# A change to a kernel

A Trainium2 kernel in raw Bass. Each change is traced through the code before it is run; then its result is given, and at the end why.

## The kernel

This version passes the check below. Parts that the changes do not touch are left out, as marked.

~~~python
from contextlib import ExitStack
import numpy as np
import concourse.bass as bass
from concourse import mybir
ALU = mybir.AluOpType
ACT = mybir.ActivationFunctionType
F32 = mybir.dt.float32
F32R = mybir.dt.float32r
BF16 = mybir.dt.bfloat16
I32 = mybir.dt.int32
U32 = mybir.dt.uint32
AX = mybir.AxisListType.X
P = 128
BATCH, SEQ, DIM = 4, 512, 512
T = BATCH * SEQ
TILES = T // P
KT = DIM // P
SEQ_T = SEQ // P
# ... lines 19 to 22 left out
FT = (INTER + P - 1) // P
# ... lines 24 to 32 left out
EXPERTS, CHOSEN, CAP, FE = 64, 8, 256, 256
FET = FE // P
HALVES = CAP // P
# ... lines 36 to 38 left out
def need(eng, sem, n):
    if isinstance(n, int) and n <= 0:
        return
    eng.wait_ge(sem, n)
def stand(eng):
    eng.nop(nofuse=True)
class Chain:
    def __init__(self, eng, sem, base=0):
        self.eng, self.sem, self.base, self.n = eng, sem, base, 0
    def add(self, ins):
        ins.then_inc(self.sem, 1)
        self.n += 1
        return self.n
    def now(self):
        self.eng.wait_ge(self.sem, self.base + self.n)
    def link(self, ins):
        self.add(ins)
        self.now()
def scoped(nc, stack):
    def sb(name, shape, dt=F32):
        return stack.enter_context(nc.sbuf_tensor(name, shape, dt))
    def banks(name, n):
        return [stack.enter_context(nc.psum_tensor(f"{name}{i}", [P, 512], F32)) for i in range(n)]
    def sem(name):
        return stack.enter_context(nc.semaphore(name))
    return sb, banks, sem
def split_product(pe, out, a_parts, b_parts, start, stop, before_low=None):
    (a_hi, a_lo), (b_hi, b_lo) = a_parts, b_parts
    pe.matmul(out, a_hi, b_hi, start=start, stop=False)
    pe.matmul(out, a_lo, b_hi, start=False, stop=False)
    if before_low is not None:
        before_low()
    return pe.matmul(out, a_hi, b_lo, start=False, stop=stop)
# ... lines 72 to 81 left out
def phase_prepare(nc, a, x_sb, xT, kvT, kv, ident, g):
    with ExitStack() as stack:
        sb, banks, sem = scoped(nc, stack)
        GROUP = HEADS // BATCH
# ... lines 86 to 95 left out
        stats = sb("stats1", [P, TILES, 6])
        mv = sb("mv1", [P, TILES, 2])
        ve = sb("ve1", [P, TILES])
        half = sb("half1", [P, SEQ_T])
        rstd = sb("rstd1", [P, TILES])
        xn = sb("xn1", [P, 4, DIM])
        ps = banks("prep", 8)
# ... lines 103 to 134 left out
        block = stack.enter_context(nc.Block())
# ... lines 136 to 165 left out
        def _(pool):
            pool.memset(half[:, :], -0.5).then_inc(s_half, 1)
            pool.wait_ge(s_half, 1)
            for b in range(BATCH):
                pool.wait_ge(s_var, b + 1)
                lo = b * SEQ_T
                pool.tensor_tensor(rstd[:, lo:lo + SEQ_T], ve[:, lo:lo + SEQ_T], half[:, :], ALU.pow)\
                    .then_inc(s_rstd, 1)
# ... lines 174 to 245 left out
        def _(dve):
# ... lines 247 to 261 left out
            for b in range(BATCH):
# ... lines 263 to 265 left out
                ins = dve.tensor_tensor(tmp[:, r, H:], tok[:, r, 0:H], stab[:, :, H:], ALU.mult)
# ... lines 267 to 287 left out
            ch.add(dve.tensor_tensor(g["mix"][:, 0:1], g["tmp"][:, 1:2], g["th"][:, 1:2], ALU.mult))
            ch.link(dve.tensor_tensor(g["tmp"][:, 2:3], g["tmp"][:, 0:1], g["th"][:, 1:2], ALU.mult))
            ch.add(dve.tensor_scalar(g["mix"][:, 1:2], g["tmp"][:, 2:3], 0.25, None, ALU.mult))
def phase_attention(nc, a, x_sb, xT, kvT, kv, ident, g):
    with ExitStack() as stack:
        sb, banks, sem = scoped(nc, stack)
# ... lines 294 to 307 left out
        nmax = sb("nmax", [P, 2, SEQ_T])
# ... lines 309 to 313 left out
        kept = sb("kept", [P, SEQ])
        top8 = sb("top8", [P, 8])
# ... lines 316 to 331 left out
        block = stack.enter_context(nc.Block())
        TOPK_OPS = 2 * ROUNDS + 2
# ... lines 334 to 337 left out
        def loop(eng, body):
            body(0)
            with eng.Fori(1, HEADS - 1) as i:
                body(i)
            body(HEADS - 1)
# ... lines 343 to 366 left out
            def body(h):
                weights(h)
# ... lines 369 to 422 left out
            def exps(u, b, js):
                for j in js:
                    act.wait_ge(s["max_done"], u * 4 + j + 1)
                    if j == 0:
                        need(act, s["t_full"], u * 4 - 4)
                    act.activation(attn[:, b % 2, j, :], ps_s[j % 2][:, :], ACT.Exp, bias=nmax[:, b % 2, j:j + 1],
                                   accum_out=esum[:, b % 2, j:j + 1]).then_inc(s["exp_done"], 1)
# ... lines 430 to 594 left out
        def _(dve):
            def rope_ab(u, r):
                dve.wait_ge(s["ab_full"], u * 2 + r + 1)
                need(dve, s["ab_add"], u * 2)
                for t, tab in (((0, 0), (3, QT + 1)), ((1, QT), (2, 1)))[r]:
                    ins = dve.tensor_tensor(prod[:, t, :], ps_r[r][:, :], rot[:, tab, :], ALU.mult)
                ins.then_inc(s["a_mul" if r == 0 else "b_mul"], 1)
            def rope_c(u):
                need(dve, s["c_add"], u)
                for t in range(2):
                    dve.wait_ge(s["cc_full"], u * 2 + t + 1)
                    ins = dve.tensor_tensor(prod[:, 4 + t, :], ps_r[t][:, :], rot[:, 2 + QT * t, :], ALU.mult)
# ... lines 607 to 623 left out
            def topk(h, n):
                base = h * TOPK_OPS
# ... lines 626 to 670 left out
            def body(h):
                for b in range(BATCH):
                    u = h * 4 + b
                    first = isinstance(h, int) and u == 0
                    last = isinstance(h, int) and u == UNITS - 1
# ... lines 676 to 692 left out
                        add_out(u - 1, (b - 1) % 4, (0, 1, 2))
                    if not last:
                        rope_c(u + 1)
                    if not first:
                        add_out(u - 1, (b - 1) % 4, (3,))
# ... lines 698 to 704 stand in the diff
        xT = sb("xT2", [P, 2, KT, SEQ], F32R)
# ... lines 706 to 712 stand in the diff
        stats = sb("stats2", [P, SEQ_T, 6])
        mv = sb("mv2", [P, SEQ_T, 2])
# ... lines 715 to 728 stand in the diff
            body(0)
            with eng.Fori(1, BATCH - 1) as b:
                body(b)
            body(BATCH - 1)
        def last(b):
            return isinstance(b, int) and b == BATCH - 1
        @block.sync
        def _(sp):
# ... lines 737 to 748 stand in the diff
            def gate_up(b, f):
                n = b * FT + f
# ... lines 751 to 761 stand in the diff
                n = b * FT + f
                pe.wait_ge(s["h_lo"], n + 1)
                pe.wait_ge(s["d_lo"], n + 1)
                if f == 0:
                    need(pe, s["o_add"], b * SEQ_T)
                for j in range(SEQ_T):
                    q = slice(j * P, (j + 1) * P)
# ... lines 769 to 786 stand in the diff
                n = b * FT + f
                i = [f in tiles for tiles in w_group].index(True)
                act.wait_ge(s_w[i], 16 * len(w_group[i]))
                need(act, s["u_full"], n if f == 0 else n - 1)
                act.activation(gu[:, f % 2, 0, :], lw[:, f, 0:GU_W], ACT.Copy).then_inc(s["gu_hi"], 1)
            def high_d(b, f):
                n = b * FT + f
                need(act, s["down"], n if f == 0 else n - 1)
                act.activation(dn[:, f % 2, 0, :], lw[:, f, GU_W:], ACT.Copy).then_inc(s["d_hi"], 1)
            def evac_x(b):
                for j in range(SEQ_T):
                    act.wait_ge(s["xt_full"], b * SEQ_T + j + 1)
                    act.activation(xT[:, 0, :, j * P:(j + 1) * P],
                                   ps_x[j][:, :].rearrange("p (k c) -> p k c", k=KT), ACT.Copy)\
                        .then_inc(s["xt_evac"], 1)
# ... lines 802 to 827 stand in the diff
                pool.wait_ge(s["var"], b + 1)
                pool.tensor_tensor(rstd[:, :], ve[:, :], half[:, :], ALU.pow).then_inc(s["rstd"], 1)
            def low_parts(b, f):
                n = b * FT + f
                pool.wait_ge(s["gu_hi"], n + 1)
                pool.tensor_tensor(gu[:, f % 2, 1, :], lw[:, f, 0:GU_W], gu[:, f % 2, 0, :], ALU.subtract)\
                    .then_inc(s["gu_lo"], 1)
# ... lines 835 to 853 stand in the diff
                return x_sb[:, bass.ds(b * SEQ_T + j, 1), :].rearrange("p o d -> p (o d)")
            def variance(b):
                ch = Chain(dve, s["ch"], b * STATS)
                norm_stats(dve, ch, [x_tile(b, j) for j in range(SEQ_T)], stats, mv, ve).then_inc(s["var"], 1)
# ... lines 858 to 863 stand in the diff
            def low_x(b):
                for j in range(SEQ_T):
                    dve.wait_ge(s["xt_evac"], b * SEQ_T + j + 1)
                    part = slice(j * P, (j + 1) * P)
                    dve.tensor_tensor(xT[:, 1, :, part], ps_x[j][:, :].rearrange("p (k c) -> p k c", k=KT),
                                      xT[:, 0, :, part], ALU.subtract).then_inc(s["x_lo"], 1)
# ... lines 870 to 1059 stand in the diff
                        ch.add(dve.max(top8[:, j, :], logit[:, j, :]))
                    ch.now()
                    dve.tensor_scalar(nmax[:, :], top8[:, :, 0], -1.0, None, ALU.mult).then_inc(s["nmax"], 1)
                    for j in range(SEQ_T):
                        ch.add(dve.match_replace(rest[:, j, :], top8[:, j, :], logit[:, j, :], LOWEST))
# ... lines 1065 to 1081 stand in the diff
                        ch.add(dve.scalar_tensor_tensor(w[:, j, :], prob[:, j, :], rden[:, j:j + 1], valid[:, j, :],
# ... lines 1083 to 1093 stand in the diff
        GROUP = 4
        raw = {w: sb("raw_" + w, [P, 2, KT * FE]) for w in "gud"}
        cut = {w: sb("cut_" + w, [P, 2, 2, KT * FE], F32R) for w in "gud"}
        slots = sb("slots", [P, CAP])
        slotsb = sb("slotsb", [P, CAP], BF16)
# ... lines 1099 to 1111 left out
        th = sb("th_e", [P, FET * CAP])
        u = sb("u_e", [P, FET * CAP])
        hT = sb("hT_e", [P, FET * CAP])
        hcut = sb("hcut", [P, 2, FET * CAP], F32R)
        y = sb("y_e", [P, 2, HALVES, DIM])
        ps_tab, ps_g, ps_u = banks("ps_tgu", 3)
        ps_x = banks("ps_xg", 2)
# ... lines 1119 to 1121 left out
        s = {n: sem("e_" + n) for n in """const slots cur_made pick_made tab_full tab_read ch tabled xt_full xt_evac
            gu_full tanh_done u_made h_made y_full y_evac scat out g_hi g_lo u_hi u_lo d_hi d_lo h_hi h_lo x_lo""".split()}
        block = stack.enter_context(nc.Block())
        def loop(eng, body):
            body(0)
            with eng.Fori(1, EXPERTS // GROUP - 1) as i:
                body(i)
            body(EXPERTS // GROUP - 1)
        def last_group(i):
            return isinstance(i, int) and i > 0
# ... lines 1132 to 1134 left out
        def _(sp):
            def body(i):
                for q in range(GROUP):
                    e, k = i * GROUP + q, q % 2
                    one = bass.ds(e, 1)
                    for w, name, n in (("g", "w_gate", KT), ("u", "w_up", KT), ("d", "w_down", FET)):
                        need(sp, s[w + "_hi"], e - 1)
                        need(sp, s[w + "_lo"], e - 1)
                        sp.dma_start(raw[w][:, k, :].rearrange("p (k f) -> p k f", k=n),
                                     a[name][one, :, :].rearrange("o (k p) f -> p (o k) f", p=P)).then_inc(s_w[k], 16)
# ... lines 1145 to 1149 left out
        def _(pool):
# ... lines 1151 to 1189 left out
            def body(i):
                for q in range(GROUP):
                    if not (isinstance(i, int) and i == 0 and q == 0):
                        scatter(i, q, 1)
                    if not (last_group(i) and q == GROUP - 1):
                        low_part("g", i, q, 1)
                        low_part("u", i, q, 1)
                    if not (last_group(i) and q >= GROUP - 2):
                        gather(i, q, 2)
# ... lines 1199 to 1201 left out
        def _(pe):
            def tabulate(i, q, ahead):
# ... lines 1204 to 1206 left out
                for n in range(HALVES):
                    for t in range(TILES):
                        mm = pe.matmul(ps_tab[:, n * 6:(n + 1) * 6], pick[:, k, t, n * P:(n + 1) * P],
# ... lines 1210 to 1254 left out
            def body(i):
                for q in range(GROUP):
                    gate_up(i, q)
                    if not (last_group(i) and q >= GROUP - 2):
                        tabulate(i, q, 2)
                    if not (last_group(i) and q == GROUP - 1):
                        turn(i, q, 1)
                    down(i, q)
            loop(pe, body)
        @block.scalar
        def _(act):
# ... lines 1266 to 1279 left out
            def body(i):
# ... lines 1281 to 1303 left out
        def _(dve):
# ... lines 1305 to 1308 left out
                dve.tensor_copy(cur[:, k, :], r["place"][:, :, one].rearrange("p t o -> p (t o)"))\
                    .then_inc(s["cur_made"], 1)
                dve.tensor_copy(vals[:, k, :, 0:3], r["parts"][:, :, :, one].rearrange("p t c o -> p t (c o)"))\
# ... lines 1312 to 1316 left out
            PER = 5
            def make_table(i, q, ahead):
# ... lines 1319 to 1340 left out
            def low_part_x(i, q, ahead):
                e = i * GROUP + q + ahead
                dve.wait_ge(s["xt_evac"], e * 2 + 2)
                for n in range(HALVES):
                    half = slice(n * P, (n + 1) * P)
                    ins = dve.tensor_tensor(xgT[:, 1, :, half], ps_x[n][:, :].rearrange("p (k c) -> p k c", k=KT),
                                            xgT[:, 0, :, half], ALU.subtract)
                ins.then_inc(s["x_lo"], 1)
            dve.wait_ge(s["const"], 8)
# ... lines 1350 to 1358 left out
            def body(i):
                for q in range(GROUP):
                    e = i * GROUP + q
                    dve.wait_ge(s["tanh_done"], e + 1)
                    dve.scalar_tensor_tensor(u[:, :], th[:, :], 1.0, ps_g[:, :], ALU.add, ALU.mult)\
                        .then_inc(s["u_made"], 1)
                    dve.wait_ge(s["gu_full"], e * 2 + 2)
# ... lines 1366 to 1378 stand in the diff
def build(nc, a, out):
    with ExitStack() as stack:
        def sb(name, shape, dt=F32):
            return stack.enter_context(nc.sbuf_tensor(name, shape, dt))
        ident = sb("ident", [P, P])
        g = {"raw": sb("g_raw", [P, 5]), "th": sb("g_th", [P, 5]), "tmp": sb("g_tmp", [P, 3]),
             "mix": sb("g_mix", [P, 2]), "lut": sb("g_lut", [P, LUT])}
        with nc.semaphore("s_ident") as s_ident, nc.Block() as block:
            @block.gpsimd
            def _(pool):
                pool.memset(ident[:, :], 0.0).then_inc(s_ident, 1)
                pool.wait_ge(s_ident, 1)
                pool.affine_select(out=ident[:, :], in_=ident[:, :], compare_op=ALU.not_equal, fill=1.0, base=0,
                                   pattern=[[-1, P]], channel_multiplier=1).then_inc(s_ident, 1)
        with nc.sbuf_tensor("x_sb", [P, TILES, DIM], F32) as x_sb:
            with nc.sbuf_tensor("xT", [P, KT, T], F32) as xT:
# ... lines 1395 to 1405 stand in the diff
    f = np.arange(length, dtype=np.float32)[:, None] * inv[None, :]
    return np.repeat(np.sin(f), 2, axis=-1), np.repeat(np.cos(f), 2, axis=-1)
def tables():
    half = D_CQ // 2
    sin, cos = rope(SEQ, D_CQ)
    sign = np.where(np.arange(D_CQ) < half, -1.0, 1.0).astype(np.float32)
    cols = latent_columns()
# ... lines 1413 to 1417 left out
def latent_columns():
    half = D_CQ // 2
    a, rest = np.arange(P), np.arange(P, half)
    return [a, a + half, np.concatenate([rest, rest + half]), np.concatenate([rest + half, rest])]
def kernel(**inputs):
# ... lines 1423 to 1425 left out
    cols = latent_columns()
    pad = lambda m: np.concatenate([m, np.full((FT * P - INTER, m.shape[1]), LUT, m.dtype)])
    by_tile = lambda m: pad(m).reshape(FT, P, KT, P).transpose(3, 0, 2, 1).reshape(P, FT, KT * P)
    down = pad(v["L0_ffn_down_idx"].T).reshape(FT, P, DIM).transpose(1, 0, 2)
# ... lines 1430 to 1459 left out
~~~

## The check

Each version is built for the chip and then run in the instruction-level simulator with its race detector on. The run must end, and the outputs must be finite and agree with the reference within bounds. A version can fail by a data race, a semaphore race, a deadlock, NaN or inf, wrong values, a read of memory that it has not written, or a refusal by the build. The simulator fills memory that was never written with NaN and refuses most reads of bytes that still belong to an earlier tile.

## Change 1, to the kernel above

~~~diff
--- before.py
+++ after.py
@@ -698,7 +698,7 @@
             loop(dve, body)
             low_part(ctx, ps_t[1], "ctx", UNITS - 1)
             add_out(UNITS - 1, 3, range(4))
-def phase_swiglu(nc, a, x_sb, ident, g):
+def phase_swiglu_mix(nc, a, x_sb, ident, g, r):
     with ExitStack() as stack:
         sb, banks, sem = scoped(nc, stack)
         lw = sb("lw", [P, FT, F_W])
@@ -706,7 +706,7 @@
         gu = sb("gu", [P, 2, 2, GU_W], F32R)
         dn = sb("dn", [P, 2, 2, DIM], F32R)
         hcut = sb("hcut2", [P, 2, 2, SEQ], F32R)
-        th = sb("th2", [P, 2, SEQ])
+        th = sb("th2", [P, SEQ])
         u = sb("u2", [P, SEQ])
         h = sb("h2", [P, SEQ])
         xn = sb("xn2", [P, SEQ_T, DIM])
@@ -715,14 +715,43 @@
         ve = sb("ve2", [P, SEQ_T])
         half = sb("half2", [P, SEQ_T])
         rstd = sb("rstd2", [P, SEQ_T])
-        ps_g = banks("ps_g", 2)
-        ps_u = banks("ps_u", 2)
+        kept = sb("kept_m", [P, SEQ_T, SEQ])
+        stats3 = sb("stats3", [P, SEQ_T, 6])
+        mv3 = sb("mv3", [P, SEQ_T, 2])
+        ve3 = sb("ve3", [P, SEQ_T])
+        rstd3 = sb("rstd3", [P, SEQ_T])
+        scl = sb("scl", [P, SEQ_T])
+        shift = sb("shift", [P, SEQ_T])
+        xnT = sb("xnT", [P, SEQ_T, DIM])
+        gw = sb("gw", [P, KT, EXPERTS])
+        logit = sb("logit", [P, SEQ_T, EXPERTS])
+        rest = sb("rest", [P, SEQ_T, EXPERTS])
+        top8 = sb("rtop8", [P, SEQ_T, 8])
+        nmax = sb("rnmax", [P, SEQ_T])
+        prob = sb("prob", [P, SEQ_T, EXPERTS])
+        psum_e = sb("psum_e", [P, SEQ_T])
+        rden = sb("rden", [P, SEQ_T])
+        sel = sb("sel", [P, SEQ_T, EXPERTS])
+        selb = sb("selb", [P, SEQ_T, EXPERTS], BF16)
+        valid = sb("valid", [P, SEQ_T, EXPERTS])
+        taken = sb("taken", [P, EXPERTS])
+        takenb = sb("takenb", [P, EXPERTS], BF16)
+        count = sb("count", [P, EXPERTS])
+        posp = sb("posp", [P, SEQ_T, EXPERTS])
+        w = sb("rw", [P, SEQ_T, EXPERTS])
+        before = sb("before", [P, P], BF16)
+        ones = sb("ones", [P, P], BF16)
+        zeros = sb("zeros", [P, DIM])
+        ps_g, ps_u = banks("ps_gu", 2)
         ps_o = banks("ps_o", SEQ_T)
-        ps_x = (ps_g[1], ps_u[1], ps_g[0], ps_u[0])
+        ps_m = banks("ps_m", 2)
+        ps_x = (ps_m[0], ps_m[1], ps_g, ps_u)
         w_group = (range(0, 1), range(1, 2), range(2, 5), range(5, FT))
         s_w = [sem(f"f_w{i}") for i in range(len(w_group))]
         s = {n: sem("f_" + n) for n in """half ch var rstd xn_made xt_full xt_evac x_lo gu_hi gu_lo d_hi d_lo
-            g_full u_full tanh_done u_made h_made h_hi h_lo down o_add""".split()}
+            g_full u_full tanh_done u_made h_made h_hi h_lo down o_add
+            kept_in gw_in const a_full a_used m_var m_rstd m_ch x_new m_xn xn_out acc_out m_xt_full m_xt_evac
+            l_full nmax prob_done selb_made p_full routed""".split()}
         block = stack.enter_context(nc.Block())
         STATS = 2 * SEQ_T
         def loop(eng, body):
@@ -737,12 +766,28 @@
             for i, tiles in enumerate(w_group):
                 for f in tiles:
                     sp.dma_start(lw[:, f, :], a["lutw"][:, f * F_W:(f + 1) * F_W]).then_inc(s_w[i], 16)
+            sp.dma_start(gw[:, :, :], a["gw"]).then_inc(s["gw_in"], 16)
+            sp.wait_ge(s["const"], 4)
+            for k in range(HALVES):
+                sp.dma_start(a["acc"][T + k * P:T + (k + 1) * P, :], zeros[:, :]).then_inc(s["acc_out"], 16)
+            for m in range(BATCH):
+                need(sp, s["x_new"], m * SEQ_T)
+                sp.dma_start(kept[:, :, :], a["kept"][m * SEQ_T:(m + 1) * SEQ_T].rearrange("i p n -> p i n"))\
+                    .then_inc(s["kept_in"], 16)
+                rows = slice(m * SEQ, (m + 1) * SEQ)
+                sp.wait_ge(s["x_new"], (m + 1) * SEQ_T)
+                sp.dma_start(a["acc"][rows].rearrange("(i p) d -> p i d", p=P), x_sb[:, m * SEQ_T:(m + 1) * SEQ_T, :])\
+                    .then_inc(s["acc_out"], 16)
+                sp.wait_ge(s["m_xn"], (m + 1) * SEQ_T)
+                sp.dma_start(a["xn"][rows].rearrange("(i p) d -> p i d", p=P), xn[:, :, :]).then_inc(s["xn_out"], 16)
+            sp.wait_ge(s["acc_out"], 16 * (HALVES + BATCH))
+            sp.wait_ge(s["xn_out"], 16 * BATCH)
         @block.tensor
         def _(pe):
             def turn(b, js):
                 for j in js:
                     pe.wait_ge(s["xn_made"], b * SEQ_T + j + 1)
-                    need(pe, s["h_made"], b * FT - (1 if j < 2 else 0))
+                    need(pe, s["routed"] if j < 2 else s["h_made"], b - 1 if j < 2 else b * FT)
                     for k in range(KT):
                         tr = pe.transpose(ps_x[j][:, k * P:(k + 1) * P], xn[:, j, k * P:(k + 1) * P], ident[:, :])
                     tr.then_inc(s["xt_full"], 1)
@@ -751,11 +796,11 @@
                 if f == 0:
                     pe.wait_ge(s["x_lo"], b * SEQ_T + SEQ_T)
                 pe.wait_ge(s["gu_lo"], n + 1)
-                need(pe, s["h_made"], n if f == 0 else n - 1)
-                for m, (ps, full) in enumerate(((ps_g, "g_full"), (ps_u, "u_full"))):
+                for m, (ps, full, used) in enumerate(((ps_g, "g_full", "u_made"), (ps_u, "u_full", "h_made"))):
+                    need(pe, s[used], n)
                     for k in range(KT):
                         cols = slice((m * KT + k) * P, (m * KT + k + 1) * P)
-                        mm = split_product(pe, ps[f % 2][:, :], (gu[:, f % 2, 0, cols], gu[:, f % 2, 1, cols]),
+                        mm = split_product(pe, ps[:, :], (gu[:, f % 2, 0, cols], gu[:, f % 2, 1, cols]),
                                            (xT[:, 0, k, :], xT[:, 1, k, :]), k == 0, k == KT - 1)
                     mm.then_inc(s[full], 1)
             def down(b, f):
@@ -769,18 +814,72 @@
                     mm = split_product(pe, ps_o[j][:, :], (hcut[:, f % 2, 0, q], hcut[:, f % 2, 1, q]),
                                        (dn[:, f % 2, 0, :], dn[:, f % 2, 1, :]), f == 0, f == FT - 1)
                 mm.then_inc(s["down"], 1)
+            def turn_kept(m, js):
+                pe.wait_ge(s["kept_in"], m * 16 + 16)
+                for j in js:
+                    if j >= 2:
+                        pe.wait_ge(s["a_used"], m * SEQ_T + j - 1)
+                    for k in range(SEQ_T):
+                        tr = pe.transpose(ps_m[j % 2][:, k * P:(k + 1) * P], kept[:, k, j * P:(j + 1) * P], ident[:, :])
+                    tr.then_inc(s["a_full"], 1)
+            def turn_mixed(m, js):
+                for j in js:
+                    pe.wait_ge(s["m_xn"], m * SEQ_T + j + 1)
+                    if j < 2:
+                        pe.wait_ge(s["a_used"], m * SEQ_T + j + 3)
+                    else:
+                        pe.wait_ge(s["m_xt_evac"], m * SEQ_T + j - 1)
+                    for k in range(KT):
+                        tr = pe.transpose(ps_m[j % 2][:, k * P:(k + 1) * P], xn[:, j, k * P:(k + 1) * P], ident[:, :])
+                    tr.then_inc(s["m_xt_full"], 1)
+            def logits(m):
+                pe.wait_ge(s["m_xt_evac"], m * SEQ_T + SEQ_T)
+                for j in range(SEQ_T):
+                    for k in range(KT):
+                        mm = pe.matmul(ps_m[0][:, j * EXPERTS:(j + 1) * EXPERTS], xnT[:, j, k * P:(k + 1) * P],
+                                       gw[:, k, :], start=(k == 0), stop=(k == KT - 1))
+                mm.then_inc(s["l_full"], 1)
+            def places(m):
+                pe.wait_ge(s["selb_made"], m + 1)
+                for j in range(SEQ_T):
+                    out = ps_m[1][:, j * EXPERTS:(j + 1) * EXPERTS]
+                    pe.matmul(out, before[:, :], selb[:, j, :], start=True, stop=False)
+                    for k in range(j):
+                        pe.matmul(out, ones[:, :], selb[:, k, :], start=False, stop=False)
+                    mm = pe.matmul(out, ones[:, :], takenb[:, :], start=False, stop=True)
+                mm.then_inc(s["p_full"], 1)
             turn(0, range(SEQ_T))
+            pe.wait_ge(s["gw_in"], 16)
+            pe.wait_ge(s["const"], 5)
             def body(b):
+                mix = not (isinstance(b, int) and b == 0)
                 for f in range(FT):
                     gate_up(b, f)
+                    if mix and f == 1:
+                        turn_kept(b - 1, (0, 1))
+                    if mix and f == 7:
+                        turn_mixed(b - 1, (0, 1))
+                    if mix and f == 8:
+                        logits(b - 1)
+                    if mix and f == 9:
+                        places(b - 1)
                     if f == FT - 1 and not last(b):
                         turn(b + 1, (0, 1))
                     if f > 0:
                         down(b, f - 1)
+                    if mix and f == 3:
+                        turn_kept(b - 1, (2, 3))
+                    if mix and f == 7:
+                        turn_mixed(b - 1, (2, 3))
                 if not last(b):
                     turn(b + 1, (2, 3))
                 down(b, FT - 1)
             loop(pe, body)
+            m = BATCH - 1
+            turn_kept(m, range(SEQ_T))
+            turn_mixed(m, range(SEQ_T))
+            logits(m)
+            places(m)
         @block.scalar
         def _(act):
             def high_gu(b, f):
@@ -802,26 +901,44 @@
             high_gu(0, 0)
             high_d(0, 0)
             evac_x(0)
+            def evac_mixed(m, js):
+                for j in js:
+                    act.wait_ge(s["m_xt_full"], m * SEQ_T + j + 1)
+                    act.activation(xnT[:, j, :], ps_m[j % 2][:, :], ACT.Copy).then_inc(s["m_xt_evac"], 1)
+            def exps(m):
+                act.wait_ge(s["nmax"], m + 1)
+                for j in range(SEQ_T):
+                    act.activation(prob[:, j, :], logit[:, j, :], ACT.Exp, bias=nmax[:, j:j + 1],
+                                   accum_out=psum_e[:, j:j + 1]).then_inc(s["prob_done"], 1)
             def body(b):
+                mix = not (isinstance(b, int) and b == 0)
                 for f in range(FT):
                     n = b * FT + f
+                    if mix and f == 9:
+                        exps(b - 1)
                     if f < FT - 1:
                         high_gu(b, f + 1)
                     act.wait_ge(s["g_full"], n + 1)
-                    need(act, s["u_made"], n if f == 0 else n - 1)
-                    act.activation(th[:, f % 2, :], ps_g[f % 2][:, :], ACT.Tanh, scale=0.5)\
+                    need(act, s["u_made"], n)
+                    act.activation(th[:, :], ps_g[:, :], ACT.Tanh, scale=0.5)\
                         .then_inc(s["tanh_done"], 1)
                     if f == FT - 1 and not last(b):
                         high_gu(b + 1, 0)
                     act.wait_ge(s["h_made"], n + 1)
                     need(act, s["down"], n if f == 0 else n - 1)
                     act.activation(hcut[:, f % 2, 0, :], h[:, :], ACT.Copy).then_inc(s["h_hi"], 1)
+                    if mix and f == 7:
+                        evac_mixed(b - 1, (0, 1))
                     if f < FT - 1:
                         high_d(b, f + 1)
+                    if mix and f == 7:
+                        evac_mixed(b - 1, (2, 3))
                 if not last(b):
                     evac_x(b + 1)
                     high_d(b + 1, 0)
             loop(act, body)
+            evac_mixed(BATCH - 1, range(SEQ_T))
+            exps(BATCH - 1)
         @block.gpsimd
         def _(pool):
             def inverse_root(b):
@@ -835,19 +952,36 @@
                 pool.wait_ge(s["d_hi"], n + 1)
                 pool.tensor_tensor(dn[:, f % 2, 1, :], lw[:, f, GU_W:], dn[:, f % 2, 0, :], ALU.subtract)\
                     .then_inc(s["d_lo"], 1)
+            def inverse_root_mixed(n):
+                pool.wait_ge(s["m_var"], n + 1)
+                pool.tensor_tensor(rstd3[:, :], ve3[:, :], half[:, :], ALU.pow).then_inc(s["m_rstd"], 1)
             pool.memset(half[:, :], -0.5).then_inc(s["half"], 1)
             pool.wait_ge(s["half"], 1)
             inverse_root(0)
             low_parts(0, 0)
+            pool.memset(zeros[:, :], 0.0).then_inc(s["const"], 1)
+            pool.memset(ones[:, :], 1.0).then_inc(s["const"], 1)
+            pool.memset(takenb[:, :], 0.0).then_inc(s["const"], 1)
+            pool.memset(taken[:, :], 0.0).then_inc(s["const"], 1)
+            pool.wait_ge(s["const"], 4)
+            pool.affine_select(out=before[:, :], in_=ones[:, :], compare_op=ALU.is_gt, fill=0.0, base=0,
+                               pattern=[[1, P]], channel_multiplier=-1).then_inc(s["const"], 1)
             def body(b):
+                mix = not (isinstance(b, int) and b == 0)
                 for f in range(FT):
                     if f < FT - 1:
                         low_parts(b, f + 1)
-                    if f == 3 and not last(b):
+                    if mix and f == 0:
+                        inverse_root_mixed(b * 2 - 2)
+                    if mix and f == 5:
+                        inverse_root_mixed(b * 2 - 1)
+                    if f == 7 and not last(b):
                         inverse_root(b + 1)
                 if not last(b):
                     low_parts(b + 1, 0)
             loop(pool, body)
+            inverse_root_mixed(BATCH * 2 - 2)
+            inverse_root_mixed(BATCH * 2 - 1)
         @block.vector
         def _(dve):
             def x_tile(b, j):
@@ -858,6 +992,8 @@
                 assert ch.n == STATS
             def normed(b):
                 dve.wait_ge(s["rstd"], b + 1)
+                need(dve, s["xn_out"], b * 16 - 16)
+                need(dve, s["m_xt_full"], b * SEQ_T - SEQ_T)
                 for j in range(SEQ_T):
                     dve.tensor_scalar(xn[:, j, :], x_tile(b, j), mv[:, j, 0:1], rstd[:, j:j + 1],
                                       ALU.subtract, ALU.mult).then_inc(s["xn_made"], 1)
@@ -870,190 +1006,63 @@
             variance(0)
             normed(0)
             low_x(0)
-            def body(b):
-                for f in range(FT):
-                    n = b * FT + f
-                    dve.wait_ge(s["tanh_done"], n + 1)
-                    dve.scalar_tensor_tensor(u[:, :], th[:, f % 2, :], 1.0, ps_g[f % 2][:, :], ALU.add, ALU.mult)\
-                        .then_inc(s["u_made"], 1)
-                    dve.wait_ge(s["u_full"], n + 1)
-                    dve.wait_ge(s["u_made"], n + 1)
-                    dve.scalar_tensor_tensor(h[:, :], u[:, :], 0.5, ps_u[f % 2][:, :], ALU.mult, ALU.mult)\
-                        .then_inc(s["h_made"], 1)
-                    dve.wait_ge(s["h_hi"], n + 1)
-                    dve.tensor_tensor(hcut[:, f % 2, 1, :], h[:, :], hcut[:, f % 2, 0, :], ALU.subtract)\
-                        .then_inc(s["h_lo"], 1)
-                    if f == 2 and not last(b):
-                        variance(b + 1)
-                    if f == 5 and not last(b):
-                        normed(b + 1)
-                if not last(b):
-                    low_x(b + 1)
-                dve.wait_ge(s["down"], b * FT + FT)
-                for j in range(SEQ_T):
-                    dve.scalar_tensor_tensor(x_tile(b, j), ps_o[j][:, :], g["th"][:, 2:3], x_tile(b, j),
-                                             ALU.mult, ALU.add).then_inc(s["o_add"], 1)
-            loop(dve, body)
-def phase_mix_route(nc, a, x_sb, ident, g, r):
-    with ExitStack() as stack:
-        sb, banks, sem = scoped(nc, stack)
-        kept = sb("kept_m", [P, 2, SEQ_T, SEQ])
-        stats = sb("stats", [P, SEQ_T, 6])
-        mv = sb("mv", [P, SEQ_T, 2])
-        ve = sb("ve", [P, SEQ_T])
-        half = sb("half", [P, SEQ_T])
-        rstd = sb("rstd", [P, SEQ_T])
-        scl = sb("scl", [P, SEQ_T])
-        shift = sb("shift", [P, SEQ_T])
-        xn = sb("xn", [P, SEQ_T, DIM])
-        xnT = sb("xnT", [P, SEQ_T, DIM])
-        gw = sb("gw", [P, KT, EXPERTS])
-        logit = sb("logit", [P, SEQ_T, EXPERTS])
-        rest = sb("rest", [P, SEQ_T, EXPERTS])
-        top8 = sb("rtop8", [P, SEQ_T, 8])
-        nmax = sb("rnmax", [P, SEQ_T])
-        prob = sb("prob", [P, SEQ_T, EXPERTS])
-        psum_e = sb("psum_e", [P, SEQ_T])
-        rden = sb("rden", [P, SEQ_T])
-        sel = sb("sel", [P, SEQ_T, EXPERTS])
-        selb = sb("selb", [P, SEQ_T, EXPERTS], BF16)
-        valid = sb("valid", [P, SEQ_T, EXPERTS])
-        taken = sb("taken", [P, EXPERTS])
-        takenb = sb("takenb", [P, EXPERTS], BF16)
-        count = sb("count", [P, EXPERTS])
-        posp = sb("posp", [P, SEQ_T, EXPERTS])
-        w = sb("rw", [P, SEQ_T, EXPERTS])
-        before = sb("before", [P, P], BF16)
-        ones = sb("ones", [P, P], BF16)
-        zeros = sb("zeros", [P, DIM])
-        ps_a = banks("ps_a", 2)
-        ps_x = banks("ps_x", 4)
-        ps_l, ps_p = banks("ps_l", 2)
-        s_kept = [sem(f"m_kept{j}") for j in range(2)]
-        s = {n: sem("m_" + n) for n in """gw_in const consts a_full a_used var rstd ch x_new xn_made xn_out acc_out xt_full
-            xt_evac l_full nmax prob_done selb_made p_full stage moe_const zero_out""".split()}
-        block = stack.enter_context(nc.Block())
-        def x_tile(b, j):
-            return x_sb[:, bass.ds(b * SEQ_T + j, 1), :].rearrange("p o d -> p (o d)")
-        @block.sync
-        def _(sp):
-            sp.dma_start(gw[:, :, :], a["gw"]).then_inc(s["gw_in"], 16)
-            with sp.Fori(0, BATCH // 2) as i:
-                for j in range(2):
-                    sp.wait_ge(s["x_new"], i * 2 * SEQ_T)
-                    sp.dma_start(kept[:, j, :, :],
-                                 a["kept"][bass.ds((i * 2 + j) * SEQ_T, SEQ_T), :, :].rearrange("i p n -> p i n"))\
-                        .then_inc(s_kept[j], 16)
-                for j in range(2):
-                    b = i * 2 + j
-                    sp.wait_ge(s["x_new"], b * SEQ_T + SEQ_T)
-                    sp.dma_start(a["acc"][bass.ds(b * SEQ, SEQ), :].rearrange("(i p) d -> p i d", p=P),
-                                 x_sb[:, bass.ds(b * SEQ_T, SEQ_T), :]).then_inc(s["acc_out"], 16)
-                    sp.wait_ge(s["xn_made"], b * SEQ_T + SEQ_T)
-                    sp.dma_start(a["xn"][bass.ds(b * SEQ, SEQ), :].rearrange("(i p) d -> p i d", p=P),
-                                 xn[:, :, :]).then_inc(s["xn_out"], 16)
-            sp.wait_ge(s["consts"], 5)
-            for k in range(HALVES):
-                sp.dma_start(a["acc"][T + k * P:T + (k + 1) * P, :], zeros[:, :]).then_inc(s["zero_out"], 16)
-            sp.wait_ge(s["zero_out"], 16 * HALVES)
-            sp.wait_ge(s["acc_out"], 16 * BATCH)
-            sp.wait_ge(s["xn_out"], 16 * BATCH)
-        @block.gpsimd
-        def _(pool):
-            pool.memset(half[:, :], -0.5).then_inc(s["consts"], 1)
-            pool.memset(zeros[:, :], 0.0).then_inc(s["consts"], 1)
-            pool.memset(ones[:, :], 1.0).then_inc(s["consts"], 1)
-            pool.memset(takenb[:, :], 0.0).then_inc(s["consts"], 1)
-            pool.memset(taken[:, :], 0.0).then_inc(s["consts"], 1)
-            pool.wait_ge(s["consts"], 5)
-            pool.affine_select(out=before[:, :], in_=ones[:, :], compare_op=ALU.is_gt, fill=0.0, base=0,
-                               pattern=[[1, P]], channel_multiplier=-1).then_inc(s["consts"], 1)
-            with pool.Fori(0, BATCH) as b:
-                for n in range(2):
-                    pool.wait_ge(s["var"], b * 2 + n + 1)
-                    pool.tensor_tensor(rstd[:, :], ve[:, :], half[:, :], ALU.pow).then_inc(s["rstd"], 1)
-        @block.tensor
-        def _(pe):
-            pe.wait_ge(s["gw_in"], 16)
-            pe.wait_ge(s["consts"], 6)
-            with pe.Fori(0, BATCH // 2) as i:
-                for slot in range(2):
-                    b = i * 2 + slot
-                    pe.wait_ge(s_kept[slot], i * 16 + 16)
-                    for j in range(SEQ_T):
-                        if j < 2:
-                            pe.wait_ge(s["a_used"], b * SEQ_T)
-                        else:
-                            pe.wait_ge(s["a_used"], b * SEQ_T + j - 1)
-                        for k in range(SEQ_T):
-                            tr = pe.transpose(ps_a[j % 2][:, k * P:(k + 1) * P], kept[:, slot, k, j * P:(j + 1) * P],
-                                              ident[:, :])
-                        tr.then_inc(s["a_full"], 1)
-                    for j in range(SEQ_T):
-                        pe.wait_ge(s["xn_made"], b * SEQ_T + j + 1)
-                        pe.wait_ge(s["xt_evac"], b * SEQ_T)
-                        for k in range(KT):
-                            tr = pe.transpose(ps_x[j][:, k * P:(k + 1) * P], xn[:, j, k * P:(k + 1) * P], ident[:, :])
-                        tr.then_inc(s["xt_full"], 1)
-                    for j in range(SEQ_T):
-                        pe.wait_ge(s["xt_evac"], b * SEQ_T + j + 1)
-                        for k in range(KT):
-                            mm = pe.matmul(ps_l[:, j * EXPERTS:(j + 1) * EXPERTS], xnT[:, j, k * P:(k + 1) * P],
-                                           gw[:, k, :], start=(k == 0), stop=(k == KT - 1))
-                        mm.then_inc(s["l_full"], 1)
-                    pe.wait_ge(s["selb_made"], b + 1)
-                    for j in range(SEQ_T):
-                        out = ps_p[:, j * EXPERTS:(j + 1) * EXPERTS]
-                        pe.matmul(out, before[:, :], selb[:, j, :], start=True, stop=False)
-                        for k in range(j):
-                            pe.matmul(out, ones[:, :], selb[:, k, :], start=False, stop=False)
-                        mm = pe.matmul(out, ones[:, :], takenb[:, :], start=False, stop=True)
-                    mm.then_inc(s["p_full"], 1)
-        @block.scalar
-        def _(act):
-            with act.Fori(0, BATCH) as b:
-                for j in range(SEQ_T):
-                    act.wait_ge(s["xt_full"], b * SEQ_T + j + 1)
-                    act.activation(xnT[:, j, :], ps_x[j][:, :], ACT.Copy).then_inc(s["xt_evac"], 1)
-                for j in range(SEQ_T):
-                    act.wait_ge(s["nmax"], b + 1)
-                    act.activation(prob[:, j, :], logit[:, j, :], ACT.Exp, bias=nmax[:, j:j + 1],
-                                   accum_out=psum_e[:, j:j + 1]).then_inc(s["prob_done"], 1)
-        @block.vector
-        def _(dve):
-            PER = 50
-            with dve.Fori(0, BATCH // 2) as i:
-                for slot in range(2):
-                    b = i * 2 + slot
-                    ch = Chain(dve, s["ch"], b * PER)
-                    tiles = [x_tile(b, j) for j in range(SEQ_T)]
-                    norm_stats(dve, ch, tiles, stats, mv, ve).then_inc(s["var"], 1)
-                    dve.wait_ge(s["rstd"], b * 2 + 1)
-                    ch.link(dve.tensor_scalar(shift[:, :], rstd[:, :], g["mix"][:, 0:1], None, ALU.mult))
+            SCALE, VAR2, SELECT, PLACE, ROUTE_OPS = 8, 15, 23, 34, 50
+            def chain(m, at):
+                return Chain(dve, s["m_ch"], m * ROUTE_OPS + at)
+            def add_columns(m, js):
+                for j in js:
+                    dve.wait_ge(s["a_full"], m * SEQ_T + j + 1)
+                    dve.scalar_tensor_tensor(x_tile(m, j), ps_m[j % 2][:, :], g["mix"][:, 1:2], x_tile(m, j),
+                                             ALU.mult, ALU.add).then_inc(s["a_used"], 1)
+            def add_rows(m, js):
+                for j in js:
+                    dve.wait_ge(s["a_used"], m * SEQ_T + j + 1)
+                    dve.scalar_tensor_tensor(x_tile(m, j), kept[:, j, :], g["mix"][:, 1:2], x_tile(m, j),
+                                             ALU.mult, ALU.add).then_inc(s["x_new"], 1)
+            def mixing(m, step):
+                tiles = [x_tile(m, j) for j in range(SEQ_T)]
+                if step == 0:
+                    dve.wait_ge(s["o_add"], m * SEQ_T + SEQ_T)
+                    stand(dve)
+                    ch = chain(m, 0)
+                    norm_stats(dve, ch, tiles, stats3, mv3, ve3).then_inc(s["m_var"], 1)
+                    assert ch.n == SCALE
+                if step == 1:
+                    ch = chain(m, SCALE)
+                    dve.wait_ge(s["m_rstd"], m * 2 + 1)
+                    ch.link(dve.tensor_scalar(shift[:, :], rstd3[:, :], g["mix"][:, 0:1], None, ALU.mult))
                     ch.link(dve.tensor_scalar(scl[:, :], shift[:, :], 1.0, None, ALU.add))
-                    ch.link(dve.scalar_tensor_tensor(shift[:, :], shift[:, :], -1.0, mv[:, :, 0], ALU.mult, ALU.mult))
+                    ch.link(dve.scalar_tensor_tensor(shift[:, :], shift[:, :], -1.0, mv3[:, :, 0], ALU.mult, ALU.mult))
                     for j in range(SEQ_T):
                         ch.add(dve.tensor_scalar(tiles[j], tiles[j], scl[:, j:j + 1], shift[:, j:j + 1],
                                                  ALU.mult, ALU.add))
                     ch.now()
+                    assert ch.n == VAR2 - SCALE
+                if step == 2:
+                    add_columns(m, (0, 1))
+                if step == 3:
+                    add_rows(m, (0, 1))
+                if step == 4:
+                    add_columns(m, (2, 3))
+                    add_rows(m, (2, 3))
+                if step == 5:
+                    dve.wait_ge(s["x_new"], m * SEQ_T + SEQ_T)
+                    stand(dve)
+                    ch = chain(m, VAR2)
+                    norm_stats(dve, ch, tiles, stats3, mv3, ve3).then_inc(s["m_var"], 1)
+                    assert ch.n == SELECT - VAR2
+                if step == 6:
+                    dve.wait_ge(s["m_rstd"], m * 2 + 2)
+                    if isinstance(m, int):
+                        need(dve, s["xn_out"], m * 16)
                     for j in range(SEQ_T):
-                        dve.wait_ge(s["a_full"], b * SEQ_T + j + 1)
-                        dve.scalar_tensor_tensor(tiles[j], ps_a[j % 2][:, :], g["mix"][:, 1:2], tiles[j],
-                                                 ALU.mult, ALU.add).then_inc(s["a_used"], 1)
-                    for j in range(SEQ_T):
-                        dve.wait_ge(s["a_used"], b * SEQ_T + j + 1)
-                        dve.scalar_tensor_tensor(tiles[j], kept[:, slot, j, :], g["mix"][:, 1:2], tiles[j],
-                                                 ALU.mult, ALU.add).then_inc(s["x_new"], 1)
-                    dve.wait_ge(s["x_new"], b * SEQ_T + SEQ_T)
-                    stand(dve)
-                    norm_stats(dve, ch, tiles, stats, mv, ve).then_inc(s["var"], 1)
-                    dve.wait_ge(s["rstd"], b * 2 + 2)
-                    dve.wait_ge(s["xn_out"], b * 16)
-                    for j in range(SEQ_T):
-                        dve.tensor_scalar(xn[:, j, :], tiles[j], mv[:, j, 0:1], rstd[:, j:j + 1],
-                                          ALU.subtract, ALU.mult).then_inc(s["xn_made"], 1)
-                    dve.wait_ge(s["l_full"], b * SEQ_T + SEQ_T)
-                    ch.link(dve.tensor_copy(logit[:, :, :], ps_l[:, 0:SEQ_T * EXPERTS]
+                        dve.tensor_scalar(xn[:, j, :], tiles[j], mv3[:, j, 0:1], rstd3[:, j:j + 1],
+                                          ALU.subtract, ALU.mult).then_inc(s["m_xn"], 1)
+            def routing(m, step):
+                if step == 8:
+                    ch = chain(m, SELECT)
+                    dve.wait_ge(s["l_full"], m + 1)
+                    ch.link(dve.tensor_copy(logit[:, :, :], ps_m[0][:, 0:SEQ_T * EXPERTS]
                                             .rearrange("p (j e) -> p j e", j=SEQ_T)))
                     stand(dve)
                     for j in range(SEQ_T):
@@ -1065,17 +1074,22 @@
                     ch.now()
                     ch.link(dve.tensor_tensor(sel[:, :, :], rest[:, :, :], logit[:, :, :], ALU.not_equal))
                     dve.tensor_copy(selb[:, :, :], sel[:, :, :]).then_inc(s["selb_made"], 1)
-                    dve.wait_ge(s["p_full"], b + 1)
-                    places = ps_p[:, 0:SEQ_T * EXPERTS].rearrange("p (j e) -> p j e", j=SEQ_T)
+                    ch.link(dve.tensor_reduce(count[:, :], sel[:, :, :].rearrange("p j e -> p e j"), AX, ALU.add))
+                    assert ch.n == PLACE - SELECT
+                if step == 9:
+                    ch = chain(m, PLACE)
+                    dve.wait_ge(s["p_full"], m + 1)
+                    places = ps_m[1][:, 0:SEQ_T * EXPERTS].rearrange("p (j e) -> p j e", j=SEQ_T)
                     ch.link(dve.scalar_tensor_tensor(valid[:, :, :], places, float(CAP), sel[:, :, :],
                                                      ALU.is_lt, ALU.mult))
-                    ch.link(dve.scalar_tensor_tensor(posp[:, :, :], places, 1.0, valid[:, :, :], ALU.add, ALU.mult))
-                    ch.add(dve.tensor_scalar(r["place"][:, bass.ds(b * SEQ_T, SEQ_T), :], posp[:, :, :], -1.0, None,
+                    dve.scalar_tensor_tensor(posp[:, :, :], places, 1.0, valid[:, :, :], ALU.add, ALU.mult)\
+                        .then_inc(s["routed"], 1)
+                    dve.wait_ge(s["routed"], m + 1)
+                    ch.add(dve.tensor_scalar(r["place"][:, bass.ds(m * SEQ_T, SEQ_T), :], posp[:, :, :], -1.0, None,
                                              ALU.add))
-                    ch.link(dve.tensor_reduce(count[:, :], sel[:, :, :].rearrange("p j e -> p e j"), AX, ALU.add))
                     ch.link(dve.tensor_tensor(taken[:, :], taken[:, :], count[:, :], ALU.add))
-                    ch.link(dve.tensor_copy(takenb[:, :], taken[:, :]))
-                    dve.wait_ge(s["prob_done"], b * SEQ_T + SEQ_T)
+                    ch.add(dve.tensor_copy(takenb[:, :], taken[:, :]))
+                    dve.wait_ge(s["prob_done"], m * SEQ_T + SEQ_T)
                     ch.link(dve.reciprocal(rden[:, :], psum_e[:, :]))
                     ch.link(dve.tensor_scalar(rden[:, :], rden[:, :], g["th"][:, 3:4], None, ALU.mult))
                     for j in range(SEQ_T):
@@ -1083,11 +1097,44 @@
                                                         ALU.mult, ALU.mult))
                     ch.now()
                     for part in range(3):
-                        dst = r["parts"][:, bass.ds(b * SEQ_T, SEQ_T), part, :]
+                        dst = r["parts"][:, bass.ds(m * SEQ_T, SEQ_T), part, :]
                         ch.link(dve.tensor_copy(dst, w[:, :, :]))
                         if part < 2:
                             ch.link(dve.tensor_tensor(w[:, :, :], w[:, :, :], dst, ALU.subtract))
-                    assert ch.n == PER, ch.n
+                    assert ch.n == ROUTE_OPS - PLACE - 1, ch.n
+            def body(b):
+                mix = not (isinstance(b, int) and b == 0)
+                for f in range(FT):
+                    n = b * FT + f
+                    dve.wait_ge(s["tanh_done"], n + 1)
+                    dve.scalar_tensor_tensor(u[:, :], th[:, :], 1.0, ps_g[:, :], ALU.add, ALU.mult)\
+                        .then_inc(s["u_made"], 1)
+                    dve.wait_ge(s["u_full"], n + 1)
+                    dve.wait_ge(s["u_made"], n + 1)
+                    dve.scalar_tensor_tensor(h[:, :], u[:, :], 0.5, ps_u[:, :], ALU.mult, ALU.mult)\
+                        .then_inc(s["h_made"], 1)
+                    dve.wait_ge(s["h_hi"], n + 1)
+                    dve.tensor_tensor(hcut[:, f % 2, 1, :], h[:, :], hcut[:, f % 2, 0, :], ALU.subtract)\
+                        .then_inc(s["h_lo"], 1)
+                    if mix:
+                        mixing(b - 1, f)
+                    if f == 7 and not last(b):
+                        variance(b + 1)
+                    if f == 8 and not last(b):
+                        normed(b + 1)
+                    if mix:
+                        routing(b - 1, f)
+                if not last(b):
+                    low_x(b + 1)
+                dve.wait_ge(s["down"], b * FT + FT)
+                for j in range(SEQ_T):
+                    dve.scalar_tensor_tensor(x_tile(b, j), ps_o[j][:, :], g["th"][:, 2:3], x_tile(b, j),
+                                             ALU.mult, ALU.add).then_inc(s["o_add"], 1)
+            dve.wait_ge(s["const"], 5)
+            loop(dve, body)
+            for step in range(FT):
+                mixing(BATCH - 1, step)
+                routing(BATCH - 1, step)
 def phase_experts(nc, a, ident, g, r, out):
     with ExitStack() as stack:
         sb, banks, sem = scoped(nc, stack)
@@ -1366,13 +1413,13 @@
                     dve.wait_ge(s["u_made"], e + 1)
                     dve.scalar_tensor_tensor(hT[:, :], u[:, :], 0.5, ps_u[:, :], ALU.mult, ALU.mult)\
                         .then_inc(s["h_made"], 1)
+                    if not (last_group(i) and q >= GROUP - 2):
+                        make_table(i, q, 2)
                     dve.wait_ge(s["h_hi"], e + 1)
                     dve.tensor_tensor(hcut[:, 1, :], hT[:, :], hcut[:, 0, :], ALU.subtract).then_inc(s["h_lo"], 1)
                     if not (last_group(i) and q == GROUP - 1):
                         low_part_x(i, q, 1)
                         low_part_d(i, q, 1)
-                    if not (last_group(i) and q >= GROUP - 2):
-                        make_table(i, q, 2)
                     if not (last_group(i) and q >= GROUP - 3):
                         make_pick(i, q, 3)
             loop(dve, body)
@@ -1395,11 +1442,10 @@
                 with nc.sbuf_tensor("kvT", [P, 2, T], F32R) as kvT, nc.sbuf_tensor("kv", [P, TILES, D_C], F32) as kv:
                     phase_prepare(nc, a, x_sb, xT, kvT, kv, ident, g)
                     phase_attention(nc, a, x_sb, xT, kvT, kv, ident, g)
-            phase_swiglu(nc, a, x_sb, ident, g)
             with nc.sbuf_tensor("place", [P, TILES, EXPERTS], F32) as place, \
                     nc.sbuf_tensor("parts", [P, TILES, 3, EXPERTS], BF16) as parts:
                 r = {"place": place, "parts": parts}
-                phase_mix_route(nc, a, x_sb, ident, g, r)
+                phase_swiglu_mix(nc, a, x_sb, ident, g, r)
                 phase_experts(nc, a, ident, g, r, out)
 def rope(length, dim):
     inv = (1.0 / 10000.0 ** (np.arange(0, dim, 2, dtype=np.float32) / np.float32(dim))).astype(np.float32)
~~~

### Trace

1. The hunks, in order.
   - `phase_swiglu` becomes `phase_swiglu_mix(..., r)`. `th` goes from `[P, 2, SEQ]` to `[P, SEQ]`.
   - Buffers of the old route phase move in (`kept`, `stats3`, `mv3`, `ve3`, `rstd3`, `xnT`, `gw`, `logit` ... `zeros`). Banks are now `ps_g, ps_u` (2), `ps_o` (4), `ps_m` (2), with `ps_x = (ps_m[0], ps_m[1], ps_g, ps_u)`. New semaphores run from `kept_in` to `routed`.
   - Sync queue: `gw`, `zeros`, `kept`, `acc` and `xn` DMAs on `gw_in`, `acc_out`, `kept_in`, `xn_out`.
   - PE: new waits in `turn` and `gate_up`; `turn_kept`, `turn_mixed`, `logits`, `places`.
   - ACT: single-buffer tanh, `evac_mixed`, `exps`.
   - Pool: constants, `inverse_root_mixed`.
   - DVE: `normed` gains waits; `mixing(m, step)` and `routing(m, step)` share `m_ch` through `chain(m, at)`, with constants `SCALE, VAR2, SELECT, PLACE, ROUTE_OPS = 8, 15, 23, 34, 50`.
   - `phase_mix_route` is removed; in the expert phase `make_table` moves earlier; `build` calls the merged phase.

2. Banks and space. 2 + 4 + 2 = 8 banks, exactly the eight 2 KiB banks per partition. For SBUF, `FT` is in a left-out line; with 11 tiles and `F_W` = 1536 the large items are `lw` 67584 bytes, `x_sb` 32768, `gu` 16384, `xT` 16384, and the total comes near 203500 plus `g_lut`. The Trainium skill's SBUF page gives about 208 KiB usable, 212992 bytes. `FT` and `LUT` are not printed, so this total is only indicative and no refusal is shown.

3. Single-buffer `ps_g`, `ps_u`, `th`. Could PE overwrite `ps_g` while it is read? `need(pe, s[used], n)` with `u_made` >= n means the reader for tile n-1 has finished; that DVE read followed ACT's tanh through `tanh_done`. `ps_u` waits for `h_made` >= n likewise. `th` is rewritten after `need(act, s["u_made"], n)`. Closed by those lines.

4. `turn(b + 1, (0, 1))` on `ps_m`. For b = 0, `routed` >= 0 is skipped; the last readers of `ps_m` were `evac_x(0)` and `low_x(0)`, covered by PE's `x_lo` wait in `gate_up(0, 0)`. For b = 1, `routed` >= 1 follows DVE's two reads of `places`, and the `logit` copy was linked before. For js (2, 3), `h_made` >= (b+1)*FT covers `ps_g` and `ps_u`. Closed.

5. `xn` has two users. `normed(b+1)` at f = 8 waits for `xn_out` >= 16b and `m_xt_full` >= 4b, which covers the DMA and transposes of m = b-1. `mixing(m, 6)` overwrites the `normed(m+1)` data after DVE passed `low_x(m+1)`, which needs `xt_evac` and hence the transposes. In the tail, m = 3 waits for `xn_out` >= 48. Closed.

6. `kept` and the DMA semaphores. The reload for m waits for `x_new` >= 4m, after `add_rows` and, through `a_used`, after the transposes. Only one `kept` DMA is in flight at a time, and only one `xn` DMA. `acc_out` is waited only at its full total, 16*6 = 96. Closed.

7. First mix trip, b = 1, m = 0, as a cycle search. DVE f=0 step 0 gives `m_var` 1; Pool answers `m_rstd` 1; f=1 scales. PE's `turn_kept` (0, 1) feeds step 2; `a_used` 1 and 2 release `turn_kept` (2, 3) at PE f=3, which feeds step 4. At f=7, `turn_mixed(0, 1)` needs `m_xn` from DVE f=6 and `a_used` 3 and 4. ACT evacuates after `h_hi`, then `turn_mixed(2, 3)` follows `down(b, 6)`; ACT's `high_d(b, 8)` needs that same `down`, issued ahead of it. `logits` feeds step 8, `selb_made` feeds `places`, and `p_full` feeds step 9. No cycle for m = 0.

8. The `m_ch` counts. Each chain waits by `self.eng.wait_ge(self.sem, self.base + self.n)`, with base `m * ROUTE_OPS + at`. Do the increments of one m add up to 50?
   - Step 0: 8, by `assert ch.n == SCALE`.
   - Step 1: 3 links and 4 adds = 7, reaching 15 = `VAR2`.
   - Step 5: 8, reaching 23 = `SELECT`.
   - Step 8: logit 1, `max` 4, `match_replace` 4, `sel` 1, `count` 1 = 11, reaching 34 = `PLACE`.
   - Step 9: `valid` 1, `place` 1, `taken` 1, `takenb` 1, `rden` 2, `w` 4, parts 3 + 2 = 15, reaching 49.

   The old list had `posp` as `ch.link`, and its total was `PER` = 50. Now `posp` carries `.then_inc(s["routed"], 1)` instead, so it no longer raises `m_ch`. The assertion `ch.n == ROUTE_OPS - PLACE - 1` holds with 15, so the build passes, but it records that only 49 increments happen per m.

9. Could another instruction supply the fiftieth? `nmax` increments `nmax`, the `selb` copy `selb_made`, `add_columns` `a_used`, `add_rows` `x_new`, the `ve` operation `m_var`, the `xn` writes `m_xn`. `stand` is a bare `nop`. `variance` uses `s["ch"]`, a different semaphore. No printed line raises `m_ch` outside the five chains, and their sizes are fixed by the asserts.

10. Running m = 1, in `body(2)`, the second and last `Fori` trip. `m_ch` stands at 49. Step 0 makes 8 increments; any internal `now` in `norm_stats` (left out) would already ask for one too many. Independent of that helper, step 1 has base 50 + 8 = 58, and its first `ch.link` waits for 59. At most 49 + 8 + 1 = 58 increments have been made, and all later ones sit behind this wait on DVE itself. The wait is never met. ACT then stalls on `h_made`, PE on `u_made` and `h_made`, Sync on `x_new`: a hang on every schedule.

11. Remaining places. `takenb` is only added, but the next `ch.link` counts it, and `places(m+1)` follows a later `selb_made`. Pool's `before` waits for `const` 4. In the expert phase `make_table` moves ahead of the `h_hi` wait; PE's `tabulate(i, q, 2)` is issued right after `gate_up`, before `down`, so no dependence on `h_lo` appears, though the body of `make_table` is left out. That phase lies beyond the hang.

12. Weighing. The bank, `xn`, `kept` and PSUM hand-offs close for m = 0, and no race or unwritten read is shown before m = 1. The fault that is certain is the stride of 50 over 49 increments: DVE waits on its own `m_ch` for ever while working on the second batch. The forecast is a deadlock.

Verdict before the run: it deadlocks (chance of passing: 3 in 100).

### Result

The version deadlocked.

~~~text
DeadlockException: Deadlock detected!
simulate(): machine quiescent with 6 timeline(s) still parked — deadlock:
  Core 0: DVE waits for an instruction of its own.
  The program has branches, so an instruction said to be still to come may never run.
  Core 0: DVE is stuck at I-6598 (EventSemaphore, just before kernel.py:79): f_m_ch (Sem206) is 53 and must be >= 54. DVE I-6559 (BNStats, kernel.py:75) adds 1 on each pass of its loop, and DVE is stuck in that loop at I-6598; 146 more instructions would add to it.
  Core 0: PE is stuck at I-4602 (EventSemaphore, just before kernel.py:67): f_gu_lo (Sem187) is 24 and must be >= 25. PL I-6271 (TensorTensor, kernel.py:950) adds 1 on each pass of its loop, and PL is stuck in that loop at I-6279; 20 more instructions would add to it.
  Core 0: ACT is stuck at I-5887 (EventSemaphore, just before kernel.py:929): f_h_made (Sem194) is 23 and must be >= 24. DVE I-6548 (TensorScalarPtr, kernel.py:1114) adds 1 on each pass of its loop, and DVE is stuck in that loop at I-6598; 21 more instructions would add to it.
  Core 0: SP is stuck at I-3986 (DMACopy, kernel.py:779): f_x_new (Sem207) is 4 and must be >= 8. DVE I-6663 (TensorScalarPtr, kernel.py:1020) adds 1 on each pass of its loop, and DVE is stuck in that loop at I-6598; 11 more instructions would add to it.
  Core 0: PL is stuck at I-6279 (TensorTensor, kernel.py:957): f_m_var (Sem204) is 2 and must be >= 3. DVE I-6606 (TensorScalarPtr, kernel.py:81) adds 1 on each pass of its loop, and DVE is stuck in that loop at I-6598; 5 more instructions would add to it.
~~~

## Trying a fix

Steps 8 and 10 found it. f_m_ch at 53 is 49 from m = 0 plus four BNStats of m = 1; the first wait of `norm_stats` asks for 50 + 4 = 54. The stride must equal the 49 increments, so `ROUTE_OPS` and its closing assert change together.

~~~diff
--- before.py
+++ after.py
@@ -1007,5 +1007,5 @@
             normed(0)
             low_x(0)
-            SCALE, VAR2, SELECT, PLACE, ROUTE_OPS = 8, 15, 23, 34, 50
+            SCALE, VAR2, SELECT, PLACE, ROUTE_OPS = 8, 15, 23, 34, 49
             def chain(m, at):
                 return Chain(dve, s["m_ch"], m * ROUTE_OPS + at)
@@ -1102,5 +1102,5 @@
                         if part < 2:
                             ch.link(dve.tensor_tensor(w[:, :, :], w[:, :, :], dst, ALU.subtract))
-                    assert ch.n == ROUTE_OPS - PLACE - 1, ch.n
+                    assert ch.n == ROUTE_OPS - PLACE, ch.n
             def body(b):
                 mix = not (isinstance(b, int) and b == 0)
~~~

With a stride of 49, every base of `m_ch` equals the increments already made, and the last chain still counts 15 = 49 - 34. No instruction, buffer or semaphore is added, and `posp` keeps its wait on `routed`. What remains is a fault that the hang hid: a hand-off of `ps_m` or `xn` in later batches, or the earlier `make_table`, whose body is left out. The printed waits for these appear to close. Chance of passing: 87 in 100.

The patched version passed the check.

The check passed, so the stride of 49 with the assert at `ROUTE_OPS - PLACE` cures the fault; the patched version was not run on a chip. It adds no order and gives up no overlap and no part of the change. The wait inside `norm_stats` lies in left-out lines, inferred from the message. The earlier `make_table` and the hand-offs of `ps_m` and `xn` passed together with the rest; no run tested them alone.

## Why change 1 failed

`Chain.now` waits for `base + n`, so a round's base may not exceed the increments that earlier rounds made; the rule comes from the code's own wait and count. Before the change `posp` was a `ch.link`, and its increment was one of the fifty that `PER` counted. A chip would hang too (not run): the Trainium skill's page on hangs names unsatisfiable semaphore waits as a cause.

The trace in hindsight. The cause was found in steps 8 to 10. Step 10 is false in "PE on `u_made` and `h_made`": PE stopped at `gu_lo` 24, needing 25, because Pool waits at `m_var` 2 for 3 and issues no further `low_parts`; `gate_up` waits for `gu_lo` before those two. The wait for 59 in step 1 of `mixing` was never reached; the stop came earlier, in step 0, which step 10 had allowed for through the left-out helper. The run settles step 7: m = 0 completed, since `f_m_ch` at 53 is its 49 increments and four of m = 1. Step 2 is false in saying that `FT` is in a left-out line and not printed: `FT = (INTER + P - 1) // P` is printed, and it is `INTER`, `F_W` and `LUT` whose values are left out. The run bears out its 11 tiles: `h_made` at 23 after the first tile of b = 2 is 2 * `FT` + 1. Step 11 on `make_table` rested on a left-out body; the patched version keeps that order and passed.

To carry over. When an instruction joins or leaves a chain, or moves to another semaphore, recount the increments per round and compare the sum with the stride of the next round's wait base. A stride above the sum makes the engine wait for ever for its own increments; a stride below it lets a wait pass too early. An assert that subtracts one to match is a sign that they differ.
